# A change to a kernel

A Trainium2 kernel in raw Bass. Each change is traced through the code before it is run; then its result is given, and at the end why.

## The inputs

From the reference program:

~~~python
kernel_name = 'mk_seq_postln_d1_jaxref_r8_8e675a'
~~~

The reference program's inputs, by name, type and shape:

~~~text
L0_attn_x: float32 [4, 512, 256]
L0_attn_Wq: float32 [256, 256]
L0_attn_bq: float32 [256]
L0_attn_Wk: float32 [256, 256]
L0_attn_bk: float32 [256]
L0_attn_Wv: float32 [256, 256]
L0_attn_bv: float32 [256]
L0_attn_Wo: float32 [256, 256]
L0_attn_bo: float32 [256]
L0_ffn_w_gate: float32 [256, 8]
L0_ffn_w_gate_up: float32 [8, 256, 256]
L0_ffn_w_down: float32 [8, 128, 256]
L0_ffn_w_sh_gate_up: float32 [256, 1024]
L0_ffn_w_sh_down: float32 [512, 256]
~~~

## The kernel

This version passes the check below. Parts that the changes do not touch are left out, as marked.

~~~python
from contextlib import ExitStack
import numpy as np
import concourse.bass as bass
from concourse import mybir
F32 = mybir.dt.float32
F32R = mybir.dt.float32r
BF16 = mybir.dt.bfloat16
I32 = mybir.dt.int32
U32 = mybir.dt.uint32
ALU = mybir.AluOpType
ACT = mybir.ActivationFunctionType
AX = mybir.AxisListType
P = 128
NB, SEQ, D = 4, 512, 256
KD = D // P
NH, DH = 16, 16
HB = P // DH
NE, TOPK, IM, IS = 8, 2, 128, 512
CS = IS // P
TB = SEQ // P
T = NB * TB
TOK = NB * SEQ
NT = -(-((TOK * TOPK + NE * (P - 1)) // P) // 4) * 4
REG = TOK + P
SPARE = NE * REG
EPS_ATT, EPS_LN = 1e-6, 1e-5
AW = KD * 2 * D + KD * D + KD * D
WKV, WQ, WO = 0, KD * 2 * D, KD * 2 * D + KD * D
SH_GU = 0
SH_DN = SH_GU + KD * 2 * IS
EX = SH_DN + CS * D
EX_W = KD * 2 * IM + D
FW = EX + NE * EX_W
CHUNK = 512
NCH = FW // CHUNK
TAG = 2
HEAT = 12
DT = D + TAG
UNIT = 2
EARLY_B = 2
AHEAD = 2
RING = 4
WORD_TILES = 8
WORDS = NT // WORD_TILES
NTW = NT + RING
E_BITS = (NE - 1).bit_length()
C_ID, C_BLK = 0, P
C_HEAD = C_BLK + P
C_DEC = C_HEAD + HB
C_EPS = C_DEC + TB
C_IOTA = C_EPS + TB
C_TRI = C_IOTA + NE
C_TILE = C_TRI + P
C_TOK = C_TILE + NTW
C_FILL = C_TOK + T
NC_ = C_FILL + TAG
def build(nc, xT, x, watt, batt, bq, wffn, wgate, consts, out):
    x_scat = nc.dram_tensor("x_slots", [SPARE + P, DT], F32).ap()
    y_scat = nc.dram_tensor("y_pairs", [2 * TOK, D], F32).ap()
    ctx = ExitStack()
    with ctx:
        def sb(name, shape, dt=F32):
            return ctx.enter_context(nc.sbuf_tensor(name, shape, dt))
        def sem(name):
            return ctx.enter_context(nc.semaphore(name))
        cst = sb("cst", [P, NC_])
        tri = sb("tri", [P, P], BF16)
        ones = sb("ones", [P, P], BF16)
        heat = sb("heat", [P, 512], BF16)
        one_f = sb("one_f", [P, P], F32R)
        b_row = sb("b_row", [P, 3 * D], F32R)
# ... lines 72 to 103 left out
        top_i = sb("top_i", [P, T, 8], U32)
        ix_f = sb("ix_f", [P, T, TOPK])
        hot = sb("hot", [P, TOPK, T * NE])
        hot_m = sb("hot_m", [P, T * NE], BF16)
        pos = sb("pos", [P, T * NE])
        slot_f = sb("slot_f", [P, TOPK, T])
        slot = sb("slot", [P, TOPK, T], U32)
        w_top = sb("w_top", [P, TOPK, T])
        wtmp = sb("wtmp", [P, 3, T])
        base = sb("base", [P, NB + 1, NE])
        pad_row = sb("pad_row", [P, NE], I32)
        row_f = sb("row_f", [P, 2, NTW])
        row_i = sb("row_i", [P, NTW], I32)
        cnt = sb("cnt", [P, 6, NE])
        cnt_i = sb("cnt_i", [P, 2, NE], I32)
        te_c, te_n = (k_sb[:, 2 * n:2 * n + 2, :].rearrange("p a d -> p (a d)")[:, 0:NTW * NE].rearrange(
            "p (t e) -> p t e", e=NE) for n in range(2))
        te_f = sb("te_f", [P, NTW])
        dst = sb("dst", [P, NT], U32)
        te_w = sb("te_w", [1, WORDS])
        te_i = sb("te_i", [1, WORDS], I32)
        b_raw = k_sb[:, 0:3, :].rearrange("p a d -> p (a d)")
        fill = sb("fill", [P, DT])
        diag = stage[:, :, :].rearrange("p a (t n) -> p (a t) n", n=P).rearrange("p (t j) n -> p t j n", j=TOPK)
        sg, hf = xt_raw[:, 0], xt_raw[:, 1]
        hh_hi = xt_hi[:, :, :, :].rearrange("p a k n -> p (a k) n")
        hh_lo = xt_lo[:, :, :, :].rearrange("p a k n -> p (a k) n")
        def hh(b):
            if b % 2 == 0:
                return hh_hi, hh_lo
            return tuple(w[:, :].rearrange("p (c n) -> p c n", c=CS) for w in (wa_hi, wa_lo))
        xg = o_sb
        ey = x1_t[:, :, :].rearrange("p k (a n) -> p (k a) n", a=2)
# ... lines 137 to 139 left out
        def xe_bank(u):
            return bank[(4, 7, 6, 3)[u]][:, 0:KD * P]
        eg = q_t[:, 0, 0:2 * IM].rearrange("p (a n) -> p a n", a=2)
        eh = q_t[:, 1, 0:2 * IM].rearrange("p (a n) -> p a n", a=2)
        def homes(o):
            return o.rearrange("p (n i j d) -> p n i j d", n=1, i=UNIT, j=TOPK, d=D)
        free = [homes(k_sb[:, :, :].rearrange("p t d -> p (t d)")),
                homes(v_sb[:, :, :, :].rearrange("p t k n -> p (t k n)")[:, 0:TB * D]),
                homes(x1_t[:, :, :].rearrange("p k n -> p (k n)")),
                homes(q_t[:, :, :].rearrange("p k n -> p (k n)")),
                homes(o_sb[:, :, :].rearrange("p t d -> p (t d)")[:, 0:TB * D])]
        n_pair = len(free)
        pair = [free[n % n_pair][:, 0] for n in range(T // UNIT)]
        ident = cst[:, C_ID:C_ID + P]
        blk = cst[:, C_BLK:C_BLK + P]
        headm = cst[:, C_HEAD:C_HEAD + HB]
        bank = [ctx.enter_context(nc.psum_tensor(f"bank{i}", [P, 512], F32)) for i in range(8)]
        lg_bank = bank[7][:, 0:TB * NE]
        h_bank, y_bank = bank[2], bank[5]
        def last_sum(t):
            return bank[(4, 7, 0, 1)[t]][:, 0:D]
        first_bank = [bank[n] for n in (0, 1, 4, 5)]
        def x1t_bank(b, m):
            return bank[(4, 6)[m]] if b == NB - 1 else bank[2 + m]
        names = """
            heat_ready b_cleared ones_ready bf_ready bias_in bias_ready cst_in small_in
# ... lines 166 to 178 left out
        S = {n: sem(n) for n in names}
        xg_in = [sem(f"xg_in{u}") for u in range(RING)]
        ey_st = [sem(f"ey_st{u}") for u in range(RING)]
        pair_in = [sem(f"pair_in{n}") for n in range(T // UNIT)]
        xt_in = [S["xt_in0"], S["xt_in1"]]
        stage_in = [S["stage_in0"], S["stage_in1"]]
        def rstd(g, link, h):
            va, y, m = nw[:, h, 0, :], nw[:, h, 1, :], nw[:, h, 3, :]
            link(g.tensor_scalar(va, mv[:, h, :, 1], EPS_LN, None, ALU.add),
                 g.tensor_scalar(m, mv[:, h, :, 0], -1.0, None, ALU.mult))
            link(g.tensor_tensor(y, va, power[:, h, :], ALU.pow))
            return g.tensor_tensor(m, m, y, ALU.mult)
        block = ctx.enter_context(nc.Block())
        @block.sync
        def _(sp):
            def load_xt(b):
                sp.dma_start(xt_raw[:, b % 2], xT[b].rearrange("p (k n) -> p k n", k=KD)).then_inc(xt_in[b % 2], 16)
            def load_res(b):
                sp.dma_start(x1[:, b * TB:(b + 1) * TB, 0:D], x[b].rearrange("(t p) d -> p t d", p=P)
                             ).then_inc(S[f"res_in{b}"], 16)
# ... lines 199 to 209 left out
            def load_chunk(i):
                if i >= 2:
                    sp.wait_ge(S["wf_split"], 2 * (i - 1))
                sp.dma_start(stage[:, i % 2, :], wffn[:, i * CHUNK:(i + 1) * CHUNK]).then_inc(stage_in[i % 2], 16)
# ... lines 214 to 223 left out
                    b = 2 if i == 2 else 3
                    sp.wait_ge(S["xhi_ready"], b - 1)
                    if b == 2:
                        sp.wait_ge(S["xlo_first"], 1)
                    else:
                        sp.wait_ge(S["xlo_ready"], 1)
                    sp.wait_ge(S["kv_mm"], TB)
                    load_xt(b)
                load_chunk(i)
            sp.wait_ge(S["pads_out"], 1)
            for e in range(NE):
                pad = sp.value_load(pad_row[0:1, e:e + 1], min_val=0, max_val=SPARE - P)
                sp.dma_start(x_scat[bass.ds(pad, P), :], fill[:, :]).then_inc(S["pads_in"], 16)
            for b in range(NB):
                sp.wait_ge(S[f"scattered{b}"], 16 * TOPK * TB)
            sp.wait_ge(S["pads_in"], 16 * NE)
            sp.wait_ge(S["spare_in"], 16)
            sp.wait_ge(S["rows_out"], 1)
            def load_tile(j, u):
                if j >= RING:
                    sp.wait_ge(S["xe_lo_out"], j - RING + 1)
                row = sp.value_load(row_i[0:1, RING - 1 + j:RING + j], min_val=0, max_val=SPARE)
                sp.dma_start(xg[:, u, :], x_scat[bass.ds(row, P), :]).then_inc(xg_in[u], 16)
            for j in range(NT):
                load_tile(j, j % RING)
            for u in range(RING):
                sp.wait_ge(ey_st[u], 16 * (NT // RING))
            for n in range(T // UNIT):
                if n >= n_pair:
                    sp.wait_ge(S["acc_out"], UNIT * (n - n_pair + 1))
                rows = slice(2 * n * UNIT * P, 2 * (n + 1) * UNIT * P)
                sp.dma_start(pair[n].rearrange("p i j d -> p i (j d)"),
                             y_scat[rows, :].rearrange("(i p j) d -> p i (j d)", p=P, j=TOPK)).then_inc(pair_in[n], 16)
            def store(b, t, tiles):
                sp.dma_start(out[b].rearrange("(t p) d -> p t d", p=P)[:, t:t + tiles, :],
                             x1[:, b * TB + t:b * TB + t + tiles, 0:D]).then_inc(S["stored"], 16)
            for b in range(NB - 1):
                for t in (0, 2):
                    sp.wait_ge(S["fin_out"], b * TB + t + 2)
                    store(b, t, 2)
            for t, tiles in ((0, 2), (2, 1), (3, 1)):
                sp.wait_ge(S["fin_last_out"], t + tiles)
                store(NB - 1, t, tiles)
            sp.wait_ge(S["stored"], 16 * (2 * NB + 1))
        @block.tensor
        def _(pe):
            mm = nc.tensor.matmul
            def split3(o, w_hi, w_lo, m_hi, m_lo, start, stop, **more):
                mm(o, w_hi, m_hi, start=start, stop=False, **more)
                mm(o, w_hi, m_lo, start=False, stop=False, **more)
                return mm(o, w_lo, m_hi, start=False, stop=stop, **more)
            def proj_kv(b, t):
                i = b * TB + t
# ... lines 277 to 302 left out
            def k_t_v(b):
                pe.wait_ge(S["kv_out"], TB * (b + 1))
                if b >= 1:
                    pe.wait_ge(S["ot_hi_out"], KD * (b - 1) + 1)
                    pe.wait_ge(S["ot_lo_out"], KD * (b - 1) + 1)
                for m in range(KD):
                    o = bank[4][:, m * (P + 1):(m + 1) * (P + 1)]
                    for t in range(TB):
                        last = mm(o, k_sb[:, t, m * P:(m + 1) * P], v_sb[:, t, m, :],
                                  start=(t == 0), stop=(t == TB - 1))
                last.then_inc(S["kvp_mm"], 1)
# ... lines 314 to 339 left out
            def proj_o(b):
                def home(t):
                    return bank[5 + t % 2][:, 0:D]
                def bias(t):
                    mm(home(t), one_f[:, :], b_row[:, 2 * D:3 * D], start=True, stop=False)
                def product(t, k):
                    c = slice(t * P, (t + 1) * P)
                    w = slice(WO + k * D, WO + (k + 1) * D)
                    return split3(home(t), ot_hi[:, k, c], ot_lo[:, k, c], wa_hi[:, w], wa_lo[:, w], False, k == KD - 1)
                bias(0)
                bias(1)
# ... lines 351 to 364 left out
            def x1_transposed(b):
                pe.wait_ge(S["x1_out"], TB * (b + 1))
                if b < NB - 2:
                    pe.wait_ge(S["q_out"], KD * (b + 3))
                for t in range(TB):
                    for m in range(KD):
                        last = nc.tensor.transpose(x1t_bank(b, m)[:, t * P:(t + 1) * P],
                                                   x1[:, b * TB + t, m * P:(m + 1) * P], ident)
                last.then_inc(S["x1t_mm"], 1)
            def router(b):
                pe.wait_ge(S["x1f_out"], KD * (b + 1))
                pe.wait_ge(S["ot_lo_out"], KD * min(b + 2, NB))
                if b >= 1:
                    pe.wait_ge(S["lg_out"], b)
                for t in range(TB):
                    for k in range(KD):
                        last = mm(lg_bank[:, t * NE:(t + 1) * NE], x1_t[:, k, t * P:(t + 1) * P], wg_sb[:, k, :],
                                  start=(k == 0), stop=(k == KD - 1))
                last.then_inc(S["lg_mm"], 1)
            def ranks(b):
                pe.wait_ge(S["hot_out"], b + 1)
                if b == 0:
                    pe.wait_ge(S["bf_ready"], 1)
                if b >= 2:
                    pe.wait_ge(S["r_out"], T)
                    pe.wait_ge(S["base_out"], b)
                o = bank[4 if b < 2 else 5][:, 0:(TB + 1) * NE]
                h = hot_m[:, b * TB * NE:(b + 1) * TB * NE]
                mm(o[:, 0:TB * NE], tri[:, :], h, start=True, stop=False, skip_group_check=True)
                for s in range(1, TB + 1):
                    last = mm(o[:, s * NE:], ones[:, :], h[:, 0:(TB + 1 - s) * NE], start=False, stop=(s == TB),
                              skip_group_check=True)
                last.then_inc(S["rank_mm"], 1)
            def shared_gu(b, c, part=None, ks=range(KD)):
                i = b * CS + c
                if c == 0:
                    pe.wait_ge(S["x1hi_out"], KD * (b + 1))
                    pe.wait_ge(S["x1lo_out"], KD * (b + 1))
                if i >= 2:
                    pe.wait_ge(S["sh_out"], i - 1)
                for g in range(2) if part is None else (part,):
                    o = bank[2 * (i % 2) + g][:, :]
                    for k in ks:
                        w = slice(SH_GU + k * 2 * IS + g * IS + c * P, SH_GU + k * 2 * IS + g * IS + (c + 1) * P)
                        last = split3(o, wf_hi[:, w], wf_lo[:, w], x1t_hi[:, b, k, :], x1t_lo[:, b, k, :],
                                      k == 0, k == KD - 1)
                if part != 0 and ks[-1] == KD - 1:
                    last.then_inc(S["sgu_mm"], 1)
            words = []
            def experts_word():
                q = len(words)
                words.append(pe.value_load(te_i[0:1, q:q + 1], min_val=0, max_val=(1 << (E_BITS * WORD_TILES)) - 1))
            def expert_of(j):
                return pe.snap((words[j // WORD_TILES] >> (E_BITS * (j % WORD_TILES))) & (NE - 1))
            def last_rows(t):
                i = T - TB + t
                o = last_sum(t)
                if t == 2:
                    pe.wait_ge(S["sh_out"], NB * CS - 1)
                pe.wait_ge(pair_in[i // UNIT], 16)
                for j in range(TOPK):
                    mm(o, diag[:, t, j, :], pair[i // UNIT][:, i % UNIT, j, :], start=(j == 0), stop=False)
                mm(o, ident, x1[:, i, 0:D], start=False, stop=False)
            def shared_dn(b, h):
                if h == 0:
                    pe.wait_ge(S["shh_out"], CS * (b + 1))
                    pe.wait_ge(S["shl_out"], CS * (b + 1))
                if b in (1, 2):
                    pe.wait_ge(S["sres_out"], 2 * (b - 1) + h + 1)
                m_hi, m_lo = hh(b)
                for t in (2 * h, 2 * h + 1):
                    o = last_sum(t) if b == NB - 1 else bank[5 + h][:, (t % 2) * D:(t % 2 + 1) * D]
                    for c in range(CS):
                        w = slice(SH_DN + c * D, SH_DN + (c + 1) * D)
                        n = slice(t * P, (t + 1) * P)
                        last = split3(o, m_hi[:, c, n], m_lo[:, c, n], wf_hi[:, w], wf_lo[:, w],
                                      c == 0 and b < NB - 1, c == CS - 1)
                    if b == NB - 1 or t % 2:
                        last.then_inc(S["sdn_mm"], 1)
            def first_kv():
                def product(t, k):
                    mm(first_bank[t][:, :], xt_raw[:, 0, k, t * P:(t + 1) * P],
                       wa_raw[:, WKV + k * 2 * D:WKV + (k + 1) * 2 * D], start=(k == 0), stop=False)
                def bias(t):
                    mm(first_bank[t][:, :], one_f[:, :], b_row[:, 0:2 * D], start=False, stop=True
                       ).then_inc(S["kv_mm"], 1)
# ... lines 451 to 475 left out
            for b in range(NB):
# ... lines 477 to 496 left out
                else:
                    pe.wait_ge(S["kv_out"], T)
                    pe.wait_ge(S["wf_split"], 2 * (EX // CHUNK))
                    shared_gu(0, 0, part=0)
                    attend(b, range(0, 2))
                    shared_gu(0, 0, part=1)
                    ranks(b - 2)
                    x1_transposed(b - 1)
                    attend(b, range(2, TB))
                    pe.wait_ge(S["x1f_out"], KD * (NB - 1))
                    shared_gu(0, 1, part=0)
                    o_transposed(b)
                    shared_gu(0, 1, part=1)
                    shared_gu(0, 2, part=0)
                    proj_o(b)
                if b >= 1:
                    router(b - 1)
            shared_gu(0, 2, part=1)
            shared_gu(0, 3)
            ranks(NB - 2)
            shared_gu(1, 0)
            x1_transposed(NB - 1)
            shared_gu(1, 1)
            router(NB - 1)
            shared_gu(1, 2)
            ranks(NB - 1)
            shared_gu(1, 3)
            pe.wait_ge(S["base_out"], NB)
            shared_dn(0, 0)
            shared_dn(0, 1)
            pe.wait_ge(S["te_out"], 1)
            shared_gu(2, 0, part=0)
            experts_word()
            shared_gu(2, 0, part=1)
            experts_word()
            shared_dn(1, 0)
            shared_dn(1, 1)
            def e_transposed(j, u, rounds):
                pe.wait_ge(xg_in[u], 16 * rounds)
                o = xe_bank(u)
                for k in range(KD):
                    last = nc.tensor.transpose(o[:, k * P:(k + 1) * P], xg[:, u, k * P:(k + 1) * P], ident)
                last.then_inc(S["xt_e_mm"], 1)
            ex_hi, ex_lo = (o[:, EX:].rearrange("p (e n) -> p e n", e=NE) for o in (wf_hi, wf_lo))
            def e_gate_up(j, u, e):
                pe.wait_ge(S["xe_lo_out"], j + 1)
                o = bank[u % 2][:, 0:2 * IM]
                for k in range(KD):
                    n = slice(k * 2 * IM, (k + 1) * 2 * IM)
                    last = split3(o, xe_hi[:, u, k, :], xe_lo[:, u, k, :], ex_hi[:, bass.ds(e, 1), n],
                                  ex_lo[:, bass.ds(e, 1), n], k == 0, k == KD - 1)
                last.then_inc(S["egu_mm"], 1)
            def e_h_transposed(j, u):
                pe.wait_ge(S["eh_out"], j + 1)
                if j >= 1:
                    pe.wait_ge(S["he_lo_out"], j)
                nc.tensor.transpose(h_bank[:, 0:P], eh[:, u % 2, :], ident).then_inc(S["eht_mm"], 1)
            def e_down(j, u, e, later=None):
                if j == NT - 1:
                    pe.wait_ge(S["he_lo_out"], NT)
                if j >= 1:
                    pe.wait_ge(S["ey_out"], j)
                w_hi, w_lo = (w[:, bass.ds(e, 1), KD * 2 * IM:] for w in (ex_hi, ex_lo))
                mm(y_bank[:, 0:D], he_hi[:, u % 2, :], w_hi, start=True, stop=False)
                mm(y_bank[:, 0:D], he_hi[:, u % 2, :], w_lo, start=False, stop=False)
                e = expert_of(later) if later is not None else None
                mm(y_bank[:, 0:D], he_lo[:, u % 2, :], w_hi, start=False, stop=True).then_inc(S["ey_mm"], 1)
                return e
            pe.wait_ge(S["wf_split"], 2 * NCH)
            expert = [expert_of(0), expert_of(1), expert_of(2)]
            shared_gu(2, 1, part=0, ks=[0])
            experts_word()
            shared_gu(2, 1, part=0, ks=[1])
            experts_word()
            e_transposed(0, 0, 1)
            e_transposed(1, 1, 1)
            shared_gu(2, 1, part=1, ks=[0])
            experts_word()
            shared_gu(2, 1, part=1, ks=[1])
            pe.wait_ge(S["sres_out"], EARLY_B * 2)
            e_transposed(2, 2, 1)
            e_gate_up(0, 0, expert[0])
            e_gate_up(1, 1, expert[1])
            pe.wait_ge(S["sh_out"], EARLY_B * CS + AHEAD)
            e_transposed(3, 3, 1)
            e_h_transposed(0, 0)
            e_transposed(4, 0, 2)
            e_gate_up(2, 2, expert[2])
            e_h_transposed(1, 1)
            expert.append(e_down(0, 0, expert[0], 3))
            for s in range(2, NT + 1):
                if s + 3 < NT:
                    e_transposed(s + 3, (s + 3) % RING, (s + 3) // RING + 1)
                if s + 1 < NT:
                    e_gate_up(s + 1, (s + 1) % RING, expert[s + 1])
                if s >= NT - 1:
                    shared_gu(2, AHEAD, part=0, ks=[s - (NT - 1)])
                if s < NT:
                    e_h_transposed(s, s % RING)
                expert.append(e_down(s - 1, (s - 1) % RING, expert[s - 1], s + 2 if s + 2 < NT else None))
            shared_gu(2, AHEAD, part=1)
            pe.wait_ge(S["he_lo_out"], NT)
            for c in range(AHEAD + 1, CS):
                shared_gu(2, c)
            shared_gu(3, 0)
            pe.wait_ge(S["ey_out"], NT)
            shared_dn(2, 0)
            shared_dn(2, 1)
            for c in range(1, CS):
                shared_gu(3, c)
            pe.wait_ge(S["diag_out"], TB * TOPK)
            for t in range(TB):
                last_rows(t)
            shared_dn(3, 0)
            shared_dn(3, 1)
        @block.scalar
        def _(act):
            copy, activation = nc.scalar.copy, nc.scalar.activation
            HS = SEQ // 2
            def load_half(h, into):
                act.dma_start(xt_raw[:, 0, :, h * HS:(h + 1) * HS],
                              xT[0].rearrange("p (k n) -> p k n", k=KD)[:, :, h * HS:(h + 1) * HS]).then_inc(into, 16)
            load_half(0, S["xt_half_in"])
            act.wait_ge(S["b_cleared"], 3)
            act.dma_start(b_raw[0:1, :], batt).then_inc(S["bias_in"], 16)
            act.dma_start(b_raw[32:33, :], batt).then_inc(S["bias_in"], 16)
            load_half(1, xt_in[0])
            activation(warm[:, 1:2], warm[:, 0:1], ACT.Silu)
            def split_x_hi(b):
                act.wait_ge(xt_in[b % 2], 16 * (b // 2 + 1))
                if b >= 2:
                    act.wait_ge(S["q_mm"], KD * (b - 1))
                for k in range(KD):
                    last = copy(xt_hi[:, b % 2, k, :], xt_raw[:, b % 2, k, :])
                last.then_inc(S["xhi_ready"], 1)
            def kv_out(b, t):
                act.wait_ge(S["kv_mm"], b * TB + t + 1)
                if b >= 1 and t == 0:
                    act.wait_ge(S["kvp_mm"], b)
                o = first_bank[t] if b == 0 else bank[t % 2]
                activation(k_sb[:, t, :], o[:, 0:D], ACT.Relu, scale=cst[:, C_DEC + t:C_DEC + t + 1])
                copy(v_sb[:, t, :, 0:P], o[:, D:2 * D].rearrange("p (k n) -> p k n", k=KD)).then_inc(S["kv_out"], 1)
            def q_out(b, ms=range(KD)):
                for m in ms:
                    act.wait_ge(S["q_mm"], KD * b + m + 1)
                    if b >= 1:
                        act.wait_ge(S["num_mm"], TB * b)
                    activation(q_t[:, m, :], bank[2 + m][:, :], ACT.Relu, bias=bq_sb[:, m:m + 1]).then_inc(S["q_out"], 1)
            def ot_hi_out(b):
                if b >= 1:
                    act.wait_ge(S["y_mm"], TB * b)
                for m in range(KD):
                    act.wait_ge(S["ot_mm"], KD * b + m + 1)
                    copy(ot_hi[:, m, :], bank[(4, 7)[m]][:, :]).then_inc(S["ot_hi_out"], 1)
            def x1_apply(b):
                if b == NB - 1:
                    act.wait_ge(S["nw_last_out"], 1)
                else:
                    act.wait_ge(S["nw_out"], b + 1)
                for t in range(TB):
                    r = x1[:, b * TB + t, 0:D]
                    activation(r, r, ACT.Identity, scale=nw[:, b, 1, t:t + 1], bias=nw[:, b, 3, t:t + 1]
                               ).then_inc(S["x1_out"], 1)
            def x1f_out(b):
                act.wait_ge(S["x1t_mm"], b + 1)
                if b >= 1:
                    act.wait_ge(S["lg_mm"], b)
                    act.wait_ge(S["x1lo_out"], KD * b)
                for m in range(KD):
                    copy(x1_t[:, m, :], x1t_bank(b, m)[:, :]).then_inc(S["x1f_out"], 1)
                act.wait_ge(S["x1f_out"], KD * (b + 1))
                for m in range(KD):
                    copy(x1t_hi[:, b, m, :], x1_t[:, m, :]).then_inc(S["x1hi_out"], 1)
            def shared_sg(b, c):
                i = b * CS + c
                act.wait_ge(S["sgu_mm"], i + 1)
                if i >= 2:
                    act.wait_ge(S["sh_out"], i - 1)
                activation(sg[:, i % 2, :], bank[2 * (i % 2)][:, :], ACT.Silu).then_inc(S["sg_out"], 1)
            def shared_hh(b, c):
                i = b * CS + c
                act.wait_ge(S["sh_out"], i + 1)
                if c == 0 and b == 1:
                    act.wait_ge(S["y_mm"], T)
                if c == 0 and b >= 2:
                    act.wait_ge(S["sdn_mm"], 2 * (b - 1))
                copy(hh(b)[0][:, c, :], hf[:, i % 2, :]).then_inc(S["shh_out"], 1)
# ... lines 684 to 731 left out
            act.wait_ge(S["gap_out"], 1)
            activation(wtmp[:, 1, :], wtmp[:, 0, :], ACT.Exp).then_inc(S["exp_out"], 1)
            activation(warm[:, 1:2], warm[:, 0:1], ACT.Silu)
            shared_sg(2, 0)
            shared_hh(2, 0)
            def e_x_hi(j, u):
                act.wait_ge(S["xt_e_mm"], j + 1)
                copy(xe_hi[:, u, :, :], xe_bank(u).rearrange("p (k n) -> p k n", k=KD)
                     ).then_inc(S["xe_hi_out"], 1)
            def e_silu(j, u):
                act.wait_ge(S["egu_mm"], j + 1)
                activation(eg[:, u % 2, :], bank[u % 2][:, 0:IM], ACT.Silu).then_inc(S["eg_out"], 1)
            def e_h_hi(j, u):
                act.wait_ge(S["eht_mm"], j + 1)
                copy(he_hi[:, u % 2, :], h_bank[:, 0:P]).then_inc(S["he_hi_out"], 1)
            def e_y(j, u, rounds):
                act.wait_ge(S["ey_mm"], j + 1)
                if rounds is not None:
                    act.wait_ge(ey_st[u], 16 * rounds)
                copy(ey[:, u, :], y_bank[:, 0:D]).then_inc(S["ey_out"], 1)
            act.wait_ge(S["y_mm"], T)
            act.wait_ge(S["lg_mm"], NB)
            act.wait_ge(S["num_mm"], T)
            e_x_hi(0, 0)
            e_x_hi(1, 1)
            shared_sg(2, 1)
            e_x_hi(2, 2)
            e_silu(0, 0)
            shared_hh(2, 1)
            e_silu(1, 1)
            e_x_hi(3, 3)
            e_h_hi(0, 0)
            e_x_hi(4, 0)
            e_silu(2, 2)
            e_h_hi(1, 1)
            act.wait_ge(S["x1lo_out"], KD * NB)
            e_y(0, 0, None)
            for s in range(2, 2 + RING - 1):
                e_x_hi(s + 3, (s + 3) % RING)
                e_silu(s + 1, (s + 1) % RING)
                e_h_hi(s, s % RING)
                e_y(s - 1, s - 1, None)
            with act.Fori(0, NT // RING - 2) as i:
                for v in range(RING):
                    s = i * RING + (v + RING + 1)
                    e_x_hi(s + 3, v)
                    e_silu(s + 1, (v + 2) % RING)
                    e_h_hi(s, (v + 1) % RING)
                    e_y(s - 1, v, i + 1)
            for s in range(NT - 3, NT + 1):
                if s + 1 < NT:
                    e_silu(s + 1, (s + 1) % RING)
                if s < NT:
                    e_h_hi(s, s % RING)
                e_y(s - 1, (s - 1) % RING, (s - 1) // RING)
            def apply_norm(b, t):
                if b < EARLY_B:
                    act.wait_ge(S["ln_out"], b + 1)
                else:
                    act.wait_ge(S["mean_out"], 1)
                r = x1[:, b * TB + t, 0:D]
                activation(r, r, ACT.Identity, scale=nw[:, b, 1, t:t + 1], bias=nw[:, b, 3, t:t + 1]
                           ).then_inc(S["fin_out"], 1)
            for b, c in [(2, c) for c in range(AHEAD, CS)] + [(3, c) for c in range(CS)]:
                shared_sg(b, c)
                shared_hh(b, c)
            def root(b, ts):
                act.wait_ge(S["bn_out"], b * TB + ts.stop)
                activation(nw[:, b, 0, ts], mv[:, b, ts, 1], ACT.Sqrt, bias=eps_ln[:, 0:1]).then_inc(S["std_out"], 1)
            activation(warm[:, 1:2], warm[:, 0:1], ACT.Sqrt)
            for b in range(EARLY_B):
                for t in range(TB):
                    apply_norm(b, t)
            root(2, slice(0, TB))
            root(3, slice(0, 2))
            apply_norm(2, 0)
# ... lines 808 to 813 left out
        def _(dve):
            v = nc.vector
            chain = [0]
            def link(*instructions):
                for ins in instructions:
                    chain[0] += 1
                    ins.then_inc(S["dve_chain"], 1)
                dve.wait_ge(S["dve_chain"], chain[0])
            def split_w(at, n):
                raw = wa_raw[:, at:at + n]
                link(v.tensor_copy(wa_hi[:, at:at + n], raw))
                return v.tensor_tensor(wa_lo[:, at:at + n], raw, wa_hi[:, at:at + n].bitcast(F32), ALU.subtract)
            v.memset(heat[:, :], 0.0).then_inc(S["heat_ready"], 1)
            v.memset(warm[:, :], 0.0).then_inc(S["b_cleared"], 1)
# ... lines 828 to 834 left out
            def split_first_x_lo(h, made, done):
                dve.wait_ge(made, 1)
                n = slice(h * SEQ // 2, (h + 1) * SEQ // 2)
                v.tensor_tensor(xt_lo[:, 0, :, n], xt_raw[:, 0, :, n], xt_hi[:, 0, :, n].bitcast(F32), ALU.subtract
                                ).then_inc(done, 1)
# ... lines 840 to 857 left out
            v.memset(cnt[:, 1, :], 1.0)
            link(v.tensor_scalar(base[:, 0, :], cst[:, C_IOTA:C_IOTA + NE], float(REG), None, ALU.mult))
            def kvm_out(b):
                dve.wait_ge(S["kvp_mm"], b + 1)
                if b >= 1:
                    dve.wait_ge(S["num_mm"], TB * b)
                o = bank[4][:, 0:KD * (P + 1)].rearrange("p (m n) -> p m n", m=KD)
                v.tensor_tensor(kvm[:, :, 0:P], o[:, :, 0:P], blk.unsqueeze(1).broadcast_to([P, KD, P]), ALU.mult)
                v.tensor_tensor(kvm[:, :, P:P + HB], o[:, :, P:P + 1].broadcast_to([P, KD, HB]),
                                headm.unsqueeze(1).broadcast_to([P, KD, HB]), ALU.mult).then_inc(S["kvm_out"], 1)
            def o_out(b, t):
                dve.wait_ge(S["num_mm"], TB * b + t + 1)
                o = bank[5 + t % 2][:, 0:KD * (P + HB)].rearrange("p (k n) -> p k n", k=KD)
                zt = z[:, t % 2]
                link(v.tensor_scalar(zt, o[:, :, P:P + HB], cst[:, C_EPS + t:C_EPS + t + 1], None, ALU.add))
                link(v.reciprocal(zt, zt))
                if t == 0 and b >= 1:
                    dve.wait_ge(S["ot_mm"], KD * b)
                v.tensor_tensor(o_sb[:, t, 0:D].rearrange("p (k h e) -> p k h e", k=KD, h=HB),
                                o[:, :, 0:P].rearrange("p k (h e) -> p k h e", h=HB),
                                zt.unsqueeze(3).broadcast_to([P, KD, HB, DH]), ALU.mult).then_inc(S["o_out"], 1)
            def ot_lo_out(b):
                if b >= 1:
                    dve.wait_ge(S["y_mm"], TB * b)
                for m in range(KD):
                    dve.wait_ge(S["ot_hi_out"], KD * b + m + 1)
                    v.tensor_tensor(ot_lo[:, m, :], bank[(4, 7)[m]][:, :], ot_hi[:, m, :].bitcast(F32),
                                    ALU.subtract).then_inc(S["ot_lo_out"], 1)
            def moments(b):
                dve.wait_ge(S[f"res_in{b}"], 16)
                def stats(t):
                    dve.wait_ge(S["r_out"], TB * b + t + 1)
                    v.bn_stats(stat[:, t, :], x1[:, b * TB + t, 0:D]).then_inc(S["st_out"], 1)
# ... lines 891 to 900 left out
            def top_two(b):
# ... lines 902 to 909 left out
                link(last)
                link(v.tensor_copy(ix_f[:, ts, :], top_i[:, ts, 0:TOPK]))
                es = slice(b * TB * NE, (b + 1) * TB * NE)
                iota = cst[:, C_IOTA:C_IOTA + NE].unsqueeze(1).broadcast_to([P, TB, NE])
                for j in range(TOPK):
                    last = v.tensor_tensor(hot[:, j, es].rearrange("p (t e) -> p t e", t=TB), iota,
                                           ix_f[:, ts, j:j + 1].broadcast_to([P, TB, NE]), ALU.is_equal)
# ... lines 917 to 920 left out
            def shared_h(b, c):
                i = b * CS + c
                dve.wait_ge(S["sg_out"], i + 1)
                if i >= 2:
                    dve.wait_ge(S["shh_out"], i - 1)
                    dve.wait_ge(S["shl_out"], i - 1)
                v.tensor_tensor(hf[:, i % 2, :], bank[2 * (i % 2) + 1][:, :], sg[:, i % 2, :], ALU.mult
                                ).then_inc(S["sh_out"], 1)
            def shared_lo(b, c):
                i = b * CS + c
                dve.wait_ge(S["shh_out"], i + 1)
                m_hi, m_lo = hh(b)
                v.tensor_tensor(m_lo[:, c, :], hf[:, i % 2, :], m_hi[:, c, :].bitcast(F32), ALU.subtract
                                ).then_inc(S["shl_out"], 1)
            def shared_out(b, h):
                dve.wait_ge(S["sdn_mm"], 2 * b + h + 1)
                r = x1[:, b * TB + 2 * h:b * TB + 2 * h + 2, 0:D]
                if h == 0:
                    dve.wait_ge(S[f"scattered{b}"], 16 * TOPK * TB)
                v.tensor_tensor(r, bank[5 + h][:, :].rearrange("p (i d) -> p i d", i=2), r, ALU.add
                                ).then_inc(S["sres_out"], 1)
            def gap():
                v.tensor_tensor(wtmp[:, 0, :], top_v[:, :, 1], top_v[:, :, 0], ALU.subtract).then_inc(S["gap_out"], 1)
            def slots(b):
# ... lines 945 to 952 left out
                dve.wait_ge(S["base_out"], b + 1)
                link(v.tensor_tensor(hot[:, :, es], hot[:, :, es], pos[:, es].unsqueeze(1).broadcast_to([P, TOPK, TB * NE]),
                                     ALU.mult))
                link(v.tensor_reduce(slot_f[:, :, ts], hot[:, :, es].rearrange("p j (t e) -> p j t e", e=NE), AX.X, ALU.add))
                v.tensor_copy(slot[:, :, ts], slot_f[:, :, ts]).then_inc(S["slots_out"], 1)
            def tile_experts():
                c, ct = cnt, cnt_i
                v.tensor_copy(pad_row[:, :], base[:, NB, :]).then_inc(S["pads_out"], 1)
                link(v.tensor_tensor(c[:, 5, :], base[:, NB, :], base[:, 0, :], ALU.subtract))
                link(v.tensor_scalar(ct[:, 0, :], c[:, 5, :], float(P - 1), None, ALU.add))
                link(v.tensor_scalar(ct[:, 1, :], ct[:, 0, :], P.bit_length() - 1, None, ALU.logical_shift_right))
                link(v.tensor_copy(c[:, 0, :], ct[:, 1, :]))
                link(v.tensor_tensor_scan(c[:, 2, :], c[:, 1, :], c[:, 0, :], 0.0, ALU.mult, ALU.add))
                nth = cst[:, C_TILE:C_TILE + NTW]
                link(v.tensor_tensor(te_c[:, :, :], c[:, 2, :].unsqueeze(1).broadcast_to([P, NTW, NE]),
                                     nth.unsqueeze(2).broadcast_to([P, NTW, NE]), ALU.is_le))
                link(v.tensor_tensor(te_n[:, :, :], te_c[:, :, :], c[:, 0, :].unsqueeze(1).broadcast_to([P, NTW, NE]),
                                     ALU.mult),
                     v.tensor_reduce(te_f[:, :], te_c[:, :, :], AX.X, ALU.add))
                link(v.tensor_reduce(row_f[:, 0, :], te_n[:, :, :], AX.X, ALU.add))
                link(v.tensor_tensor(row_f[:, 0, :], nth, row_f[:, 0, :], ALU.subtract),
                     v.tensor_scalar(row_f[:, 1, :], te_f[:, :], float(REG), None, ALU.mult))
                link(v.scalar_tensor_tensor(row_f[:, 0, :], row_f[:, 0, :], float(P), row_f[:, 1, :], ALU.mult, ALU.add),
                     v.tensor_scalar(te_f[:, :], te_f[:, :], float(NE - 1), None, ALU.min))
                v.tensor_scalar(row_i[:, :], row_f[:, 0, :], float(SPARE), None, ALU.min).then_inc(S["rows_out"], 1)
                def column(n):
                    return te_f[0:1, RING - 1:RING - 1 + NT].rearrange("p (q w) -> p q w", w=WORD_TILES)[:, :, n]
                link(v.tensor_copy(te_w[:, :], column(WORD_TILES - 1)))
                for n in reversed(range(WORD_TILES - 1)):
                    word = te_w if n else te_i
                    ins = v.scalar_tensor_tensor(word[:, :], te_w[:, :], float(1 << E_BITS), column(n), ALU.mult, ALU.add)
                    if n:
                        link(ins)
                ins.then_inc(S["te_out"], 1)
            def weights():
                dve.wait_ge(S["exp_out"], 1)
                link(v.tensor_scalar(wtmp[:, 2, :], wtmp[:, 1, :], 1.0, None, ALU.add))
                link(v.reciprocal(w_top[:, 0, :], wtmp[:, 2, :]))
                v.tensor_tensor(w_top[:, 1, :], wtmp[:, 1, :], w_top[:, 0, :], ALU.mult).then_inc(S["wtop_out"], 1)
                dve.wait_ge(S["wtop_out"], 1)
            def e_x_lo(j, u):
                dve.wait_ge(S["xe_hi_out"], j + 1)
                v.scalar_tensor_tensor(dst[:, bass.ds(j, 1)], xg[:, u, D + 1:DT], te_f[:, bass.ds(j + (RING - 1), 1)],
                                       xg[:, u, D:D + 1], ALU.not_equal, ALU.add).then_inc(S["dst_out"], 1)
                v.tensor_tensor(xe_lo[:, u, :, :], xe_bank(u).rearrange("p (k n) -> p k n", k=KD),
                                xe_hi[:, u, :, :].bitcast(F32), ALU.subtract).then_inc(S["xe_lo_out"], 1)
            def e_h(j, u):
                dve.wait_ge(S["eg_out"], j + 1)
                v.tensor_tensor(eh[:, u % 2, :], bank[u % 2][:, IM:2 * IM], eg[:, u % 2, :], ALU.mult
                                ).then_inc(S["eh_out"], 1)
            def e_h_lo(j, u):
                dve.wait_ge(S["he_hi_out"], j + 1)
                v.tensor_tensor(he_lo[:, u % 2, :], h_bank[:, 0:P], he_hi[:, u % 2, :].bitcast(F32),
                                ALU.subtract).then_inc(S["he_lo_out"], 1)
            for b in range(NB - 1):
# ... lines 1008 to 1010 left out
                for t in range(TB):
                    o_out(b, t)
                    if b >= 2 and t == 2:
                        slots(b - 2)
                ot_lo_out(b)
# ... lines 1016 to 1040 left out
            shared_h(1, 1)
            top_two(b)
            shared_lo(1, 1)
            shared_h(1, 2)
            slots(b)
            gap()
            shared_lo(1, 2)
            tile_experts()
            shared_h(1, 3)
            shared_lo(1, 3)
            shared_out(0, 0)
            shared_out(0, 1)
            weights()
            shared_h(2, 0)
            shared_lo(2, 0)
            shared_out(1, 0)
            dve.wait_ge(S["wf_split"], 2 * NCH)
            for t in range(TB):
                for j in range(TOPK):
                    i = T - TB + t
                    v.tensor_scalar(diag[:, t, j, :], ident, w_top[:, j, i:i + 1], None, ALU.mult
                                    ).then_inc(S["diag_out"], 1)
            shared_out(1, 1)
            e_x_lo(0, 0)
            e_x_lo(1, 1)
            shared_h(2, 1)
            e_x_lo(2, 2)
            e_h(0, 0)
            shared_lo(2, 1)
            e_h(1, 1)
            e_x_lo(3, 3)
            e_h_lo(0, 0)
            e_x_lo(4, 0)
            e_h(2, 2)
            e_h_lo(1, 1)
            with dve.Fori(0, NT // RING - 2) as i:
                for w in range(RING):
                    s = i * RING + (w + 2)
                    e_x_lo(s + 3, (w + 1) % RING)
                    e_h(s + 1, (w + 3) % RING)
                    e_h_lo(s, (w + 2) % RING)
            for s in range(NT - RING - 2, NT):
                if s + 3 < NT:
                    e_x_lo(s + 3, (s + 3) % RING)
                if s + 1 < NT:
                    e_h(s + 1, (s + 1) % RING)
                e_h_lo(s, s % RING)
            def combine(n):
                dve.wait_ge(pair_in[n], 16)
                dve.wait_ge(S["sres_out"], n + 1)
                for j in reversed(range(TOPK)):
                    for i in range(n * UNIT, (n + 1) * UNIT):
                        r = x1[:, i, 0:D]
                        ins = v.scalar_tensor_tensor(r, pair[n][:, i % UNIT, j, :], w_top[:, j, i:i + 1], r,
                                                     ALU.mult, ALU.add)
                        if j == 0:
                            ins.then_inc(S["acc_out"], 1)
                    if j:
                        link(ins)
            def last_moments(b, ts):
                for t in ts:
                    r = x1[:, b * TB + t, 0:D]
                    if b < NB - 1:
                        dve.wait_ge(S["acc_out"], b * TB + t + 1)
                    else:
                        dve.wait_ge(S["sdn_mm"], 2 * b + t + 1)
                        r = last_sum(t)
                    last = v.bn_stats(stat_end[:, b, t, :], r)
                link(last)
                for t in ts:
                    v.bn_aggr(mv[:, b, t, :], stat_end[:, b, t, :]).then_inc(S["bn_out"], 1)
            def inverse(b, ts, roots):
                dve.wait_ge(S["std_out"], roots)
                link(v.reciprocal(nw[:, b, 1, ts], nw[:, b, 0, ts]))
            def apply_norm(b, t):
                v.tensor_scalar(x1[:, b * TB + t, 0:D], last_sum(t), mv[:, b, t, 0:1], nw[:, b, 1, t:t + 1],
                                ALU.subtract, ALU.mult).then_inc(S["fin_last_out"], 1)
            def h_and_lo(b, c):
                shared_h(b, c)
                shared_lo(b, c)
            for c in range(AHEAD, CS):
                h_and_lo(2, c)
            h_and_lo(3, 0)
# ... lines 1124 to 1154 left out
        def _(pool):
# ... lines 1156 to 1163 left out
            def link(*instructions):
                for ins in instructions:
                    chain[0] += 1
                    ins.then_inc(S["pool_chain"], 1)
                pool.wait_ge(S["pool_chain"], chain[0])
            def x1_norm(b):
                pool.wait_ge(S["mom_out"], TB * (b + 1))
                rstd(g, link, slice(b, b + 1)).then_inc(S["nw_last_out" if b == NB - 1 else "nw_out"], 1)
            def split_x_lo(b):
                pool.wait_ge(S["xhi_ready"], b + 1)
                for k in range(KD):
                    last = g.tensor_tensor(xt_lo[:, b % 2, k, :], xt_raw[:, b % 2, k, :],
                                           xt_hi[:, b % 2, k, :].bitcast(F32), ALU.subtract)
                last.then_inc(S["xlo_ready"], 1)
            def split_chunk(i):
                pool.wait_ge(stage_in[i % 2], 16 * (i // 2 + 1))
                c = slice(i * CHUNK, (i + 1) * CHUNK)
                g.tensor_copy(wf_hi[:, c], stage[:, i % 2, :]).then_inc(S["wf_split"], 1)
                pool.wait_ge(S["wf_split"], 2 * i + 1)
                g.tensor_tensor(wf_lo[:, c], stage[:, i % 2, :], wf_hi[:, c].bitcast(F32), ALU.subtract
                                ).then_inc(S["wf_split"], 1)
            def x1_lo(b):
                pool.wait_ge(S["x1hi_out"], KD * (b + 1))
                for m in range(KD):
                    g.tensor_tensor(x1t_lo[:, b, m, :], x1_t[:, m, :], x1t_hi[:, b, m, :].bitcast(F32),
                                    ALU.subtract).then_inc(S["x1lo_out"], 1)
            def scatter(b, part):
                if part == 0:
                    pool.wait_ge(S["slots_out"], b + 1)
                    pool.wait_ge(S["tags_out"], 2 * (b + 1))
                    pool.wait_ge(S["x1_out"], TB * (b + 1))
                half = TB // 2
                first = b * TB + part * half
                for t in range(first, first + half):
                    for j in range(TOPK):
                        pool.indirect_dma_start(out=x_scat,
                                                out_offset=bass.IndirectOffsetOnAxis(ap=slot[:, j, t:t + 1], axis=0),
                                                in_=x1[:, t, :], in_offset=None).then_inc(S[f"scattered{b}"], 16)
            split_x_lo(1)
            for i in range(0, 4):
# ... lines 1204 to 1230 left out
            def send(j, u):
                pool.wait_ge(S["ey_out"], j + 1)
                pool.wait_ge(S["dst_out"], j + 1)
                pool.indirect_dma_start(out=y_scat, out_offset=bass.IndirectOffsetOnAxis(ap=dst[:, j:j + 1], axis=0),
                                        in_=ey[:, u, :], in_offset=None,
                                        bounds_check=2 * TOK - 1, oob_is_err=False).then_inc(ey_st[u], 16)
            for j in range(NT):
                send(j, j % RING)
            for b in range(EARLY_B):
                pool.wait_ge(S["bn_out"], (b + 1) * TB)
                rstd(g, link, slice(b, b + 1)).then_inc(S["ln_out"], 1)
def constants():
    p = np.arange(P)
    c = np.zeros((P, NC_), np.float32)
    c[:, C_ID:C_ID + P] = np.eye(P)
    c[:, C_BLK:C_BLK + P] = p[:, None] // DH == p[None, :] // DH
    c[:, C_HEAD:C_HEAD + HB] = p[:, None] // DH == np.arange(HB)[None, :]
    decay = np.exp(-(np.arange(TB)[None, :] * P + p[:, None]).astype(np.float32) / np.float32(SEQ))
    c[:, C_DEC:C_DEC + TB] = decay
    c[:, C_EPS:C_EPS + TB] = np.float32(EPS_ATT) / decay
    c[:, C_IOTA:C_IOTA + NE] = np.arange(NE)
    c[:, C_TRI:C_TRI + P] = p[:, None] < p[None, :]
    c[:, C_TILE:C_TILE + NTW] = np.arange(NTW) - (RING - 1)
    c[:, C_TOK:C_TOK + T] = 2 * (np.arange(T)[None, :] * P + p[:, None])
    c[:, C_FILL:C_FILL + TAG] = np.stack([2 * (TOK + p), -np.ones(P)], axis=1)
    return c
def rows(w):
    return w.reshape(-1, P, w.shape[-1]).transpose(1, 0, 2).reshape(P, -1)
def kernel(**inputs):
    import concourse.bacc as bacc
    from concourse.bass_utils import run_bass_kernel_spmd
    a = {n.replace("L0_", ""): np.asarray(v) for n, v in inputs.items()}
# ... lines 1263 to 1265 left out
    arrays = {
        "xT": np.stack([rows(x[b].T) for b in range(NB)]),
        "x": x,
        "watt": np.concatenate([rows(wkv), rows(a["attn_Wq"].T), rows(a["attn_Wo"].T)], axis=1),
        "batt": np.concatenate([a["attn_bk"], a["attn_bv"], a["attn_bo"]])[None, :],
        "bq": rows(a["attn_bq"][:, None]),
        "wffn": np.concatenate([rows(a["ffn_w_sh_gate_up"]), rows(a["ffn_w_sh_down"])]
                               + [rows(w[e]) for e in range(NE) for w in (gu, dn)], axis=1),
# ... lines 1274 to 1278 left out
    aps = [nc.dram_tensor(f"in_{n}", v.shape, mybir.dt.from_np(v.dtype), kind="ExternalInput").ap()
           for n, v in arrays.items()]
    out = nc.dram_tensor("out_0", [NB, SEQ, D], F32, kind="ExternalOutput").ap()
    build(nc, *aps, out)
    r = run_bass_kernel_spmd(nc, [{f"in_{n}": v for n, v in arrays.items()}], core_ids=[0])
    return r.results[0]["out_0"]
~~~

## The check

Each version is built for the chip and then run in the instruction-level simulator with its race detector on. The run must end, and the outputs must be finite and agree with the reference within bounds. A version can fail by a data race, a semaphore race, a deadlock, NaN or inf, wrong values, a read of memory that it has not written, or a refusal by the build. The simulator fills memory that was never written with NaN and refuses most reads of bytes that still belong to an earlier tile.

## Change 1, to the kernel above

~~~diff
--- before.py
+++ after.py
@@ -20,7 +20,7 @@
 TB = SEQ // P
 T = NB * TB
 TOK = NB * SEQ
-NT = -(-((TOK * TOPK + NE * (P - 1)) // P) // 4) * 4
+NT = (TOK * TOPK + NE * (P - 1)) // P
 REG = TOK + P
 SPARE = NE * REG
 EPS_ATT, EPS_LN = 1e-6, 1e-5
@@ -41,8 +41,9 @@
 AHEAD = 2
 RING = 4
 WORD_TILES = 8
-WORDS = NT // WORD_TILES
-NTW = NT + RING
+WORDS = -(-NT // WORD_TILES)
+NTW = WORDS * WORD_TILES + RING
+LOOPS = (NT - 2 * RING) // RING
 E_BITS = (NE - 1).bit_length()
 C_ID, C_BLK = 0, P
 C_HEAD = C_BLK + P
@@ -247,7 +248,7 @@
             for j in range(NT):
                 load_tile(j, j % RING)
             for u in range(RING):
-                sp.wait_ge(ey_st[u], 16 * (NT // RING))
+                sp.wait_ge(ey_st[u], 16 * len(range(u, NT, RING)))
             for n in range(T // UNIT):
                 if n >= n_pair:
                     sp.wait_ge(S["acc_out"], UNIT * (n - n_pair + 1))
@@ -395,7 +396,7 @@
                     last = mm(o[:, s * NE:], ones[:, :], h[:, 0:(TB + 1 - s) * NE], start=False, stop=(s == TB),
                               skip_group_check=True)
                 last.then_inc(S["rank_mm"], 1)
-            def shared_gu(b, c, part=None, ks=range(KD)):
+            def shared_gu(b, c, part=None, ks=range(KD), first=0):
                 i = b * CS + c
                 if c == 0:
                     pe.wait_ge(S["x1hi_out"], KD * (b + 1))
@@ -408,7 +409,7 @@
                         w = slice(SH_GU + k * 2 * IS + g * IS + c * P, SH_GU + k * 2 * IS + g * IS + (c + 1) * P)
                         last = split3(o, wf_hi[:, w], wf_lo[:, w], x1t_hi[:, b, k, :], x1t_lo[:, b, k, :],
                                       k == 0, k == KD - 1)
-                if part != 0 and ks[-1] == KD - 1:
+                if (part is None or part != first) and ks[-1] == KD - 1:
                     last.then_inc(S["sgu_mm"], 1)
             words = []
             def experts_word():
@@ -568,14 +569,14 @@
             experts_word()
             shared_gu(2, 1, part=0, ks=[1])
             experts_word()
-            e_transposed(0, 0, 1)
-            e_transposed(1, 1, 1)
             shared_gu(2, 1, part=1, ks=[0])
             experts_word()
+            e_transposed(0, 0, 1)
             shared_gu(2, 1, part=1, ks=[1])
+            e_transposed(1, 1, 1)
+            e_gate_up(0, 0, expert[0])
             pe.wait_ge(S["sres_out"], EARLY_B * 2)
             e_transposed(2, 2, 1)
-            e_gate_up(0, 0, expert[0])
             e_gate_up(1, 1, expert[1])
             pe.wait_ge(S["sh_out"], EARLY_B * CS + AHEAD)
             e_transposed(3, 3, 1)
@@ -590,11 +591,11 @@
                 if s + 1 < NT:
                     e_gate_up(s + 1, (s + 1) % RING, expert[s + 1])
                 if s >= NT - 1:
-                    shared_gu(2, AHEAD, part=0, ks=[s - (NT - 1)])
+                    shared_gu(2, AHEAD, part=NT % 2, ks=[s - (NT - 1)], first=NT % 2)
                 if s < NT:
                     e_h_transposed(s, s % RING)
                 expert.append(e_down(s - 1, (s - 1) % RING, expert[s - 1], s + 2 if s + 2 < NT else None))
-            shared_gu(2, AHEAD, part=1)
+            shared_gu(2, AHEAD, part=1 - NT % 2, first=NT % 2)
             pe.wait_ge(S["he_lo_out"], NT)
             for c in range(AHEAD + 1, CS):
                 shared_gu(2, c)
@@ -755,8 +756,8 @@
             e_x_hi(0, 0)
             e_x_hi(1, 1)
             shared_sg(2, 1)
+            e_silu(0, 0)
             e_x_hi(2, 2)
-            e_silu(0, 0)
             shared_hh(2, 1)
             e_silu(1, 1)
             e_x_hi(3, 3)
@@ -771,14 +772,16 @@
                 e_silu(s + 1, (s + 1) % RING)
                 e_h_hi(s, s % RING)
                 e_y(s - 1, s - 1, None)
-            with act.Fori(0, NT // RING - 2) as i:
+            with act.Fori(0, LOOPS) as i:
                 for v in range(RING):
                     s = i * RING + (v + RING + 1)
                     e_x_hi(s + 3, v)
                     e_silu(s + 1, (v + 2) % RING)
                     e_h_hi(s, (v + 1) % RING)
                     e_y(s - 1, v, i + 1)
-            for s in range(NT - 3, NT + 1):
+            for s in range(RING + 1 + LOOPS * RING, NT + 1):
+                if s + 3 < NT:
+                    e_x_hi(s + 3, (s + 3) % RING)
                 if s + 1 < NT:
                     e_silu(s + 1, (s + 1) % RING)
                 if s < NT:
@@ -976,7 +979,7 @@
                      v.tensor_scalar(te_f[:, :], te_f[:, :], float(NE - 1), None, ALU.min))
                 v.tensor_scalar(row_i[:, :], row_f[:, 0, :], float(SPARE), None, ALU.min).then_inc(S["rows_out"], 1)
                 def column(n):
-                    return te_f[0:1, RING - 1:RING - 1 + NT].rearrange("p (q w) -> p q w", w=WORD_TILES)[:, :, n]
+                    return te_f[0:1, RING - 1:RING - 1 + WORDS * WORD_TILES].rearrange("p (q w) -> p q w", w=WORD_TILES)[:, :, n]
                 link(v.tensor_copy(te_w[:, :], column(WORD_TILES - 1)))
                 for n in reversed(range(WORD_TILES - 1)):
                     word = te_w if n else te_i
@@ -1064,8 +1067,8 @@
             e_x_lo(0, 0)
             e_x_lo(1, 1)
             shared_h(2, 1)
+            e_h(0, 0)
             e_x_lo(2, 2)
-            e_h(0, 0)
             shared_lo(2, 1)
             e_h(1, 1)
             e_x_lo(3, 3)
@@ -1073,13 +1076,13 @@
             e_x_lo(4, 0)
             e_h(2, 2)
             e_h_lo(1, 1)
-            with dve.Fori(0, NT // RING - 2) as i:
+            with dve.Fori(0, LOOPS) as i:
                 for w in range(RING):
                     s = i * RING + (w + 2)
                     e_x_lo(s + 3, (w + 1) % RING)
                     e_h(s + 1, (w + 3) % RING)
                     e_h_lo(s, (w + 2) % RING)
-            for s in range(NT - RING - 2, NT):
+            for s in range(2 + LOOPS * RING, NT):
                 if s + 3 < NT:
                     e_x_lo(s + 3, (s + 3) % RING)
                 if s + 1 < NT:
~~~

### Trace

1. Hunks in order.
   - NT loses its rounding to a multiple of 4.
   - WORDS is rounded up, NTW is derived from WORDS, and LOOPS is new.
   - SP's final wait on `ey_st[u]` counts tiles per slot.
   - `shared_gu` gains `first`, and its `sgu_mm` condition changes.
   - PE prologue: `e_transposed(0)`, `e_transposed(1)` and `e_gate_up(0)` move (banks 4, 7, 0).
   - PE end: the half of `shared_gu(2, AHEAD)` issued first is chosen by `NT % 2` (banks 0, 1).
   - ACT: `e_silu(0)` goes before `e_x_hi(2)`; loop count and tail change.
   - DVE: `column` takes WORDS*WORD_TILES entries; `e_h(0)` goes before `e_x_lo(2)`; loop count and tail change.

2. Constants. TOK*TOPK = 4096 and NE*(P-1) = 1016, so 5112 // 128 = 39; the old value was 40. Are 39 tiles always enough? The sum over experts of ceil(c/128) is at most the sum of (c+127)/128 = 39.94, so an integer of at most 39. WORDS = 5 and NTW = 44, both as before. LOOPS = (39-8)//4 = 7. `te_c` needs 44*8 = 352 of the 512 elements in its two rows. `C_TILE` keeps its width, so every constant offset stays. `dst` shrinks to 39 columns.

3. `column`: `te_f[0:1, 3:43]` is 40 entries of 44, split 5 by 8, matching `te_w` of [1, 5]. Entry 39 of the tile list is computed by the `NTW`-wide instructions but no PE word field is used for it. `expert_of(38)` uses `words[4]`. `experts_word()` is called twice before `shared_dn(1, 0)` and three times after the expert list, so five words exist before `e_down(0, 0, expert[0], 3)`. The initial `expert_of(0..2)` need only `words[0]`.

4. Slot counts. Pool sends j = 0..38 with u = j % 4: slots 0, 1, 2 get 10 sends and slot 3 gets 9 (3, 7, ..., 35). `16 * len(range(u, NT, RING))` gives 160, 160, 160, 144. The old form would have asked 16*9 of each; the new one waits for the full totals. The Trainium skill's DMA page says a semaphore in flight must reach its full 16 per DMA; successive sends in a slot do not overlap, since ACT's `e_y` waits for the slot's previous send before rewriting `ey`.

5. ACT trips. Before the loop: `e_x_hi` 0..7, `e_silu` 0..5, `e_h_hi` 0..4, `e_y` 0..3. First trip, i=0, v=0: s=5 gives `e_x_hi(8,0)`, `e_silu(6,2)`, `e_h_hi(5,1)`, `e_y(4,0,1)`. Middle, i=3, v=2: s=19 gives `e_x_hi(22,2)`, `e_silu(20,0)`, `e_h_hi(19,3)`, `e_y(18,2,4)`. Last, i=6, v=3: s=32 gives `e_x_hi(35,3)`, `e_silu(33,1)`, `e_y(31,3,7)`. The tail is `range(33, 40)`: s=33 starts with `e_x_hi(36,0)`, s=35 with `e_x_hi(38,2)`; `e_silu(38)` at s=37, `e_h_hi(38)` at s=38, `e_y(38,2,9)` at s=39. Slot 2 then needs 144, which is the nine sends 2..34. Each tile appears once.

6. DVE trips. Before the loop: `e_x_lo` 0..4, `e_h` 0..2, `e_h_lo` 0..1. First: s=2 gives `e_x_lo(5,1)`, `e_h(3,3)`, `e_h_lo(2,2)`. Middle, i=3, w=1: s=15 gives 18 in slot 2, 16 in slot 0, 15 in slot 3. Last: s=29 gives 32, 30, 29. Tail `range(30, 39)`: `e_x_lo` 33..38, `e_h` 31..38, `e_h_lo` 30..38. The largest `dst` column is 38, inside 39; the largest `te_f` column is 41, inside 44.

7. Does `e_gate_up(0, 0)` before the `sres_out` wait overwrite bank 0 too early? Bank 0 was written by `shared_gu(2, 0)` (i = 8) and read by ACT's `shared_sg(2, 0)`; bank 1 by DVE's `shared_h(2, 0)`. `e_gate_up` waits `xe_lo_out >= 1`. That increment comes from `e_x_lo(0, 0)`, which DVE issues after `shared_lo(2, 0)`, and that one waits `shh_out >= 9`; ACT's `shared_hh(2, 0)` waits `sh_out >= 9`, and `shared_h(2, 0)` waits `sg_out >= 9`. All are completion increments, so both reads are finished. The `sres_out` wait guards banks 5 and 6, and `e_transposed(2, 2)` on bank 6 still follows it, as does `e_down` on bank 5.

8. Its operands: `xe_hi`/`xe_lo` slot 0 are complete at `xe_lo_out >= 1`, because `e_x_lo` waits `xe_hi_out`. Expert weights follow `pe.wait_ge(S["wf_split"], 2 * NCH)`. `expert[0]` is made above it.

9. Can the new order deadlock? PE: `e_transposed(0)`, the end of `shared_gu(2,1)` (sgu_mm 10), `e_transposed(1)`, `e_gate_up(0)`. ACT serves `e_x_hi(0)`, `e_x_hi(1)`, `shared_sg(2,1)`; DVE serves `e_x_lo(0)`, `e_x_lo(1)`, `shared_h(2,1)`. `e_gate_up(0)` needs only `e_x_lo(0)`, behind `shared_out(1, 1)`, whose `sdn_mm` 4 precedes on PE. Then `e_silu(0)` needs egu_mm 1, issued before `e_transposed(2)`; ACT therefore does not wait for tile 2 first. PE's `sres_out >= 4` was raised before `e_x_lo(0)`. `e_gate_up(1)` needs `xe_lo_out` 2, already behind. `sh_out >= 10` comes from `shared_h(2,1)`, which needs sg_out 10, ahead of `e_silu(0)` on ACT. DVE's `e_h(0)` needs eg_out 1, then `e_x_lo(2)` needs xe_hi_out 3 after `e_transposed(2)`. No edge points back.

10. Bank 0 reuse after the swap of `e_h(0)` and `e_x_lo(2)`: `e_gate_up(2, 2)` follows `e_h_transposed(0, 0)`, which waits `eh_out >= 1`, and `e_h(0)` waited for `eg_out >= 1`. ACT and DVE reads of bank 0 are thus in series and both before the new write. Bank 2 (`h_bank`) is first written after `sh_out >= 10`, with `sg` already read from it.

11. PE end. `NT % 2` = 1. Tile 38 (u = 2) uses bank 0, tile 37 (u = 1) bank 1. At s = 38, `shared_gu(2, 2, part=1, ks=[0], first=1)` has i = 10 and writes bank 2*0+1 = 1. Is tile 37 read out? At s = 37 `e_h_transposed(37)` waited `eh_out >= 38`, so yes. At s = 39 k = 1 completes the group, and `part != first` is false, so no increment. The interleaved matmuls go to banks 2 and 5, so the Trainium skill's PSUM rule that `first_mm` clears one bank's bits leaves bank 1's open group intact. After the loop, part 0 writes bank 0; `e_h_transposed(38)` at s = 38 waited `eh_out >= 39`. Here `part` 0 differs from `first` 1, so sgu_mm becomes 11 once. The TensorE page says matmuls complete in program order, so bank 1 is also done when `shared_sg(2, 2)` and `shared_h(2, 2)` read.

12. Other `shared_gu` calls: `part=0` with first 0 never increments; `part=1` increments only with k = 1; `part=None` increments. The s loop reaches s - 38 = 0 and 1, both halves of KD. `e_down(38)` at s = 39 takes the `j == NT - 1` wait on `he_lo_out` 39.

13. Remaining: `e_transposed` goes to tile 38 at s = 35; `load_tile(38)` waits `xe_lo_out >= 35`. Unused tiles clamp to row SPARE through `ALU.min`, with `spare_in` awaited. Later `shared_gu(2, 3)` uses banks 2 and 3 after `he_lo_out` 39; bank 3's last tile is 35. Left-out lines could mention NT, but NTW and WORDS are unchanged and the printed uses of NT all agree.

14. Weighing: no fault appears in counts, banks or waits. The riskiest access is the early `e_gate_up(0, 0)` write to bank 0, closed by `pe.wait_ge(S["xe_lo_out"], j + 1)` with DVE's `shared_lo` wait ahead of it. The forecast is a pass.

Verdict before the run: it passes the check (chance of passing: 91 in 100).

### Result

The version passed the check. It also gave the right result on a Trainium2 chip.

## Why change 1 passed

A near version failed with a data race:

~~~text
PsumBankConflict: PSUM bank conflict (core 0): Activation READ(bank0) and the earlier PE WRITE(bank0) both use PSUM bank 0, partitions 0-31, and nothing orders them: the earlier instruction is PE instruction #1128 and engine Activation is only synchronized with PE instructions through #1121.
Prior Instruction I-3544 :  PE Matmult out=[dt.float32@bank0_set:[[512, 128], [1, 512]]] in=[dt.float32r@x1t_hi_set+2048:[[4096, 128], [1, 512]], dt.float32r@wf_lo_set+256:[[9216, 128], [1, 128]]] start_tensor_calc=False stop_tensor_calc=False tile_size=(128, 128) tile_position=(0, 0) 
[cut]
~~~

From that version to this one:

~~~diff
--- before.py
+++ after.py
@@ -397,5 +397,5 @@
                               skip_group_check=True)
                 last.then_inc(S["rank_mm"], 1)
-            def shared_gu(b, c, part=None, ks=range(KD)):
+            def shared_gu(b, c, part=None, ks=range(KD), first=0):
                 i = b * CS + c
                 if c == 0:
@@ -410,5 +410,5 @@
                         last = split3(o, wf_hi[:, w], wf_lo[:, w], x1t_hi[:, b, k, :], x1t_lo[:, b, k, :],
                                       k == 0, k == KD - 1)
-                if part != 0 and ks[-1] == KD - 1:
+                if (part is None or part != first) and ks[-1] == KD - 1:
                     last.then_inc(S["sgu_mm"], 1)
             words = []
@@ -592,9 +592,9 @@
                     e_gate_up(s + 1, (s + 1) % RING, expert[s + 1])
                 if s >= NT - 1:
-                    shared_gu(2, AHEAD, part=0, ks=[s - (NT - 1)])
+                    shared_gu(2, AHEAD, part=NT % 2, ks=[s - (NT - 1)], first=NT % 2)
                 if s < NT:
                     e_h_transposed(s, s % RING)
                 expert.append(e_down(s - 1, (s - 1) % RING, expert[s - 1], s + 2 if s + 2 < NT else None))
-            shared_gu(2, AHEAD, part=1)
+            shared_gu(2, AHEAD, part=1 - NT % 2, first=NT % 2)
             pe.wait_ge(S["he_lo_out"], NT)
             for c in range(AHEAD + 1, CS):
~~~

The riskiest place is the end of the expert loop. With `NT` = 39 the last tile, 38, has `u % 2` = 0, so its gate and up results sit in bank 0 until `e_silu(38)` and `e_h(38)` read them. At s = 38 `shared_gu(2, AHEAD, ...)` is issued before `e_h_transposed(38)`, whose `eh_out` wait of 39 covers that tile. `part=NT % 2` puts those matmuls in bank 1, where tile 37 is finished: `e_h_transposed(37)` waited for `eh_out` 38.

The near version wrote `part=0` there, hence bank 0. Its blamed matmul decodes to that call: `x1t_hi_set+2048` is b = 2, k = 0, and `wf_lo_set+256` is c = 2, gate half. Counting PE matmuls and transposes back from #1128, #1121 is the last of `e_gate_up(38)`, so the Activation read is likely `e_silu(38)`. With 40 tiles the last one used bank 1, and the eh_out wait of 39 had already cleared bank 0.

The condition `part != first` then leaves the single `sgu_mm` increment to the half issued last, part 0. The deciding rule is the message's: two engines on one PSUM bank need an order. The skill's PSUM page says the same for a bank and quadrant.

The trace in hindsight. The forecast was right. Step 11 decided it: it placed tile 38 in bank 0 and tile 37 in bank 1, took `eh_out >= 38` as the guard of the early half and `eh_out >= 39` as that of the late half, and followed the single increment to 11. Step 14 picked the early `e_gate_up(0, 0)` as the riskiest access; the near run shows the more fragile place to be the one step 11 closed. Step 13 left open whether unprinted lines use `NT`; the pass settles that for the simulator, and the chip result was also right.

To carry over. When a loop's trip count changes parity, recheck which half of a two-bank rotation the last trip holds before any work that is slipped in ahead of that trip's wait, and check that the completion increment still sits on the half issued last.
